# A change to a kernel

A Trainium2 kernel in Tile for eight cores. Each change is traced through the code before it is run; then its result is given, and at the end why.

## The inputs

From the reference program:

~~~python
kernel_name = 'mk_sandwich_d1_jaxref_r4_0dc602'
_drawn_inputs = setup_float32
def setup_float32(seed: int=0):
    np.random.seed(seed)
    _w = jnp.asarray
    def _L0_attn_setup():
        import jax, jax.numpy as jnp
        import numpy as np
        D_MODEL = 256
        NUM_HEADS = 16
        D_K = D_MODEL // NUM_HEADS
        B, S = (4, 512)
        key = jax.random.key(0)
        k1, k2, k3 = jax.random.split(key, 3)
        x = jax.random.normal(k1, (B, S, D_MODEL), dtype=jnp.float32)
        w_qkv = jax.random.normal(k2, (3, NUM_HEADS, D_K, D_MODEL), dtype=jnp.float32) / np.sqrt(D_MODEL)
        w_o = jax.random.normal(k3, (D_MODEL, D_MODEL), dtype=jnp.float32) / np.sqrt(D_MODEL)
        return {'x': x, 'w_qkv': w_qkv, 'w_o': w_o}
    _L0_attn_in = _L0_attn_setup()
    def _L0_ffn_setup():
        import jax, jax.numpy as jnp
        import numpy as np
        D_MODEL, D_FF, RANK = (256, 1024, 64)
        B, S = (4, 1024)
        key = jax.random.key(0)
        ks = jax.random.split(key, 7)
        return {'x': jax.random.normal(ks[0], (B, S, D_MODEL), dtype=jnp.float32), 'U1': jax.random.normal(ks[1], (D_MODEL, RANK), dtype=jnp.float32) * 0.02, 'V1': jax.random.normal(ks[2], (RANK, D_FF), dtype=jnp.float32) * 0.02, 'b1': jnp.zeros((D_FF,), dtype=jnp.float32), 'U2': jax.random.normal(ks[3], (D_FF, RANK), dtype=jnp.float32) * 0.02, 'V2': jax.random.normal(ks[4], (RANK, D_MODEL), dtype=jnp.float32) * 0.02, 'b2': jnp.zeros((D_MODEL,), dtype=jnp.float32)}
    _L0_ffn_in = _L0_ffn_setup()
    _d = {'L0_attn_x': _L0_attn_in['x'], 'L0_attn_w_qkv': _L0_attn_in['w_qkv'], 'L0_attn_w_o': _L0_attn_in['w_o'], 'L0_ffn_U1': _L0_ffn_in['U1'], 'L0_ffn_V1': _L0_ffn_in['V1'], 'L0_ffn_b1': _L0_ffn_in['b1'], 'L0_ffn_U2': _L0_ffn_in['U2'], 'L0_ffn_V2': _L0_ffn_in['V2'], 'L0_ffn_b2': _L0_ffn_in['b2']}
    _x0 = _d['L0_attn_x']
    _d['L0_attn_x'] = jax.random.normal(jax.random.fold_in(jax.random.key(0), 1), (8, 1024, 256), dtype=_x0.dtype)
    del _x0
    return _d
def setup_float32(seed=0):
    import zlib
    import numpy as np
    out = dict(_drawn_inputs(seed))
    spreads = {'L0_ffn_b1': (0.0, 0.1), 'L0_ffn_b2': (0.0, 0.1)}
    factors = {'L0_ffn_U1': 3.59, 'L0_ffn_V1': 3.605}
    for name, (base, spread) in spreads.items():
        noise = np.random.default_rng([zlib.crc32(name.encode()), seed]).standard_normal(out[name].shape)
        drawn = base * np.exp(spread * noise) if base else spread * noise
        out[name] = jnp.asarray(drawn.astype(out[name].dtype))
    for name, factor in factors.items():
        out[name] = (out[name] * factor).astype(out[name].dtype)
    return out
def setup_inputs():
    return {k: jnp.asarray(v).astype(jnp.bfloat16) for k, v in setup_float32(0).items()}
~~~

## The kernel

This version passes the check below.

~~~python
from contextlib import ExitStack
from concourse import mybir
from concourse.libnrt import ArmIdentity
from concourse.kernels.custom_comms.operand import get_peer_info
import concourse.bass as bass
from concourse.masks import make_identity
FP = mybir.dt.float32
BF = mybir.dt.bfloat16
AF = mybir.ActivationFunctionType
ALU = mybir.AluOpType
EPS = 1e-5
NCH = 4
CW = 256
def input_shard_spec():
    return {"L0_attn_x": (("core_a", "core_b", "hbm"), None, None)}
def kernel(tc, ins, outs):
    nc = tc.nc
    out = outs[0]
    x_d = ins["L0_attn_x"][0].rearrange("(c t p) m -> c p t m", c=NCH, p=128)
    wqkv_d = ins["L0_attn_w_qkv"].rearrange("q h k m -> (q h k) m").rearrange("(r p) m -> p r m", p=128)
    with tc.sbuf_pool(name="const", bufs=1) as cp, \
         tc.sbuf_pool(name="work", bufs=2) as wp, \
         tc.sbuf_pool(name="ptp", bufs=8) as ptp, tc.sbuf_pool(name="gsp", bufs=3) as gp_, \
         tc.psum_pool(name="psp", bufs=1) as psp:
        def bank(b, n=1, dt=FP):
            t = psp.tile([128, 512 * n], FP, name=f"bank{b}_{n}", offset=2048 * b)
            return t[:] if dt == FP else t[:].bitcast(dt)
        pair_n = [0]
        def pair():
            pair_n[0] += 1
            return 2 * ((pair_n[0] - 1) % 3)
        def ms(dt=FP):
            return bank(7, 1, dt)
        xs = [cp.tile([128, 2, 256], BF, name=f"x{c}") for c in range(NCH)]
        wq_sb = cp.tile([128, 6, 256], BF, name="wq_sb")
        wo_sb = cp.tile([128, 2, 256], BF, name="wo_sb")
        u1 = cp.tile([128, 2, 64], BF, name="u1")
        v1 = cp.tile([128, 1024], BF, name="v1")
        u2 = cp.tile([128, 8, 64], BF, name="u2")
        v2 = cp.tile([128, 256], BF, name="v2")
        v2c = cp.tile([128, 1, 256], BF, name="v2c")
        nc.sync.dma_start(out=xs[0][:], in_=x_d[0])
        nc.gpsimd.memset(v1[64:128, :], 0.0)
        nc.gpsimd.memset(v2[64:128, :], 0.0)
        nc.scalar.dma_start(out=wq_sb[:], in_=wqkv_d)
        for c in range(1, NCH):
            nc.sync.dma_start(out=xs[c][:], in_=x_d[c])
        nc.sync.dma_start(out=wo_sb[:], in_=ins["L0_attn_w_o"].rearrange("(r p) d -> p r d", p=128))
        nc.sync.dma_start(out=u1[:], in_=ins["L0_ffn_U1"].rearrange("(c p) r -> p c r", p=128))
        nc.sync.dma_start(out=v1[0:64, :], in_=ins["L0_ffn_V1"][:, :])
        nc.sync.dma_start(out=v1[64:65, :], in_=ins["L0_ffn_b1"][:].unsqueeze(0))
        nc.sync.dma_start(out=u2[:], in_=ins["L0_ffn_U2"].rearrange("(c p) r -> p c r", p=128))
        nc.sync.dma_start(out=v2[0:64, :], in_=ins["L0_ffn_V2"][:, :])
        nc.sync.dma_start(out=v2[64:65, :], in_=ins["L0_ffn_b2"][:].unsqueeze(0))
        warm = cp.tile([128, 512], BF, name="warm")
        ident = cp.tile([128, 128], BF, name="ident")
        nhalf = cp.tile([128, 2], FP, name="nhalf")
        par = cp.tile([128, 2], FP, name="par")
        wT = cp.tile([128, 3, 2, 256], BF, name="wT")
        woT = cp.tile([128, 2, 256], BF, name="woT")
        va = cp.tile([128, 8, 16, 17], BF, name="va")
        xT = [cp.tile([128, 2, CW], BF, name=f"xT{c}") for c in range(NCH)]
        qs = [cp.tile([128, 2, CW], BF, name=f"qs{c}") for c in range(NCH)]
        qp2 = [cp.tile([128, 2, 8, CW], BF, name=f"qp{c}") for c in range(2)]
        qp = [qp2[c % 2] for c in range(NCH)]
        kT = [cp.tile([128, 2, CW], BF, name=f"kT{c}") for c in range(NCH)]
        x1 = [cp.tile([128, 2, 256], FP, name=f"x1_{c}") for c in range(NCH)]
        res = [cp.tile([128, 256], BF, name=f"res{i}") for i in range(8)]
        pT1 = [cp.tile([128, CW], BF, name=f"pT1_{c}") for c in range(5)]
        qf = [cp.tile([128, 128], BF, name=f"qf{i}") for i in range(8)]
        every = [cp.tile([128, 8, 256], BF, name=f"ev{i}") for i in range(8)]
        def stats(src, tag, split=False):
            k = len(src)
            st = wp.tile([128, 2, 6], FP, name="st" + tag)
            mv = wp.tile([128, 2, 2], FP, name="mv" + tag)
            rs = wp.tile([128, 2], FP, name="rs" + tag)
            for t in range(k):
                nc.vector.bn_stats(st[:, t, :], src[t])
            def rest():
                for t in range(k):
                    nc.vector.bn_aggr(mv[:, t, :], st[:, t, :])
                ve = wp.tile([128, 2], FP, name="ve" + tag)
                nc.vector.tensor_scalar(ve[:, 0:k], mv[:, 0:k, 1], EPS, None, op0=ALU.add)
                nc.gpsimd.tensor_tensor(rs[:, 0:k], ve[:, 0:k], nhalf[:, 0:k], op=ALU.pow)
                return mv, rs
            return rest if split else rest()
        def ln_T(src, dst, tag, split=False):
            k = len(src)
            if split:
                rest = stats(src, tag, True)
                yield 0
                mv, rs = rest()
            else:
                mv, rs = stats(src, tag)
            yield 2
            xn = wp.tile([128, 2, 256], BF, name="xn" + tag)
            for t in range(k):
                nc.vector.tensor_scalar(xn[:, t, :], src[t], mv[:, t, 0:1], rs[:, t:t + 1],
                                        op0=ALU.subtract, op1=ALU.mult)
            yield 1
            to_T([xn[:, t, :] for t in range(k)], dst)
            yield 2
        def to_T(src, dst):
            k = len(src)
            ps = ms(BF)[:, 0:256 * k].rearrange("p (a q) -> p a q", a=2)
            for mc in range(2):
                for t in range(k):
                    nc.tensor.transpose(ps[:, mc, t * 128:(t + 1) * 128], src[t][:, mc * 128:(mc + 1) * 128], ident[:])
            nc.vector.tensor_copy(dst, ps)
        def wtrans(i):
            ps = bank(pair(), 1, BF)
            for r in range(2):
                for mc in range(2):
                    nc.tensor.transpose(ps[:, mc * 256 + r * 128:mc * 256 + r * 128 + 128],
                                        wq_sb[:, 2 * i + r, mc * 128:(mc + 1) * 128], ident[:])
            dst = wT[:, i, :, :].rearrange("p c d -> p (c d)")
            return lambda: nc.scalar.copy(dst, ps[:, 0:512])
        def pad_op(eng, c, s_, b, T):
            eng.tensor_scalar(qp[c][32 * s_:32 * s_ + 32, T, 2 * s_ + b, :], qs[c][32 * s_:32 * s_ + 32, T, :],
                              par[32 * s_:32 * s_ + 32, b:b + 1], None, op0=ALU.mult)
        def qk_mm(c, qk, T, dst):
            for mc in range(2):
                nc.tensor.matmul(dst, lhsT=wT[:, qk, mc, T * 128:(T + 1) * 128], rhs=xT[c][:, mc, :], start=(mc == 0), stop=(mc == 1))
        def prep0():
            src = [xs[0][:, t, :] for t in range(2)]
            mv, rs = stats(src, "z")
            yield
            xn = wp.tile([128, 2, 256], BF, name="xnz")
            for t in range(2):
                nc.vector.tensor_scalar(xn[:, t, :], src[t], mv[:, t, 0:1], rs[:, t:t + 1], op0=ALU.subtract, op1=ALU.mult)
            yield
            to_T([xn[:, t, :] for t in range(2)], xT[0][:])
            yield
            pb, pk = pair(), pair()
            q0, q1 = bank(pb)[:, 0:256], bank(pb + 1)[:, 0:256]
            k0, k1 = bank(pk)[:, 0:256], bank(pk + 1)[:, 0:256]
            qk_mm(0, 0, 0, q0)
            qk_mm(0, 1, 0, k0)
            qk_mm(0, 0, 1, q1)
            qk_mm(0, 1, 1, k1)
            nc.vector.tensor_copy(qs[0][:, 0, :], q0)
            nc.scalar.copy(kT[0][:, 0, :], k0)
            for j in range(8):
                if j < 6:
                    pad_op(nc.vector, 0, j // 2, j % 2, 0)
                else:
                    nc.scalar.activation(qp[0][96:128, 0, j, :], q0[96:128, :], AF.Copy, scale=par[96:128, j % 2:j % 2 + 1])
            nc.scalar.copy(kT[0][:, 1, :], k1)
            nc.vector.tensor_copy(qs[0][:, 1, :], q1)
            yield
            for j in range(8):
                pad_op(nc.vector, 0, j // 2, j % 2, 1)
                if j == 2:
                    yield
            yield
        def v_gen(c):
            ps = ms().rearrange("p (t d) -> p t d", t=2)
            for t in range(2):
                for mc in range(2):
                    nc.tensor.matmul(ps[:, t, :], lhsT=xT[c][:, mc, t * 128:(t + 1) * 128], rhs=wT[:, 2, mc, :],
                                     start=(mc == 0), stop=(mc == 1))
            nc.vector.tensor_copy(va[:, 2 * c:2 * c + 2, :, 0:16], ps.rearrange("p t (h d) -> p t h d", d=16))
            yield 2
        def prep(c):
            yield from ln_T([xs[c][:, t, :] for t in range(2)], xT[c], "a", c == 1)
            pb = pair()
            ps = [bank(pb + qk).rearrange("p (t q) -> p t q", t=2) for qk in range(2)]
            for T in range(2):
                qk_mm(c, 0, T, ps[0][:, T, :])
            nc.vector.tensor_copy(qs[c][:], ps[0])
            yield 1
            for T in range(2):
                qk_mm(c, 1, T, ps[1][:, T, :])
            nc.vector.tensor_copy(kT[c][:], ps[1])
            yield 1
            while c >= 2 and now[0] + 2 < last_S[2 * c - 3]:
                yield 1
            if c == 1:
                for s_ in range(4):
                    for b in range(2):
                        pad_op(nc.vector, c, s_, b, slice(0, 2))
            else:
                for h in range(8):
                    nc.sync.dma_start(out=qp[c][16 * h:16 * h + 16, :, h, :], in_=qs[c][16 * h:16 * h + 16, :, :])
            yield 1
            yield from v_gen(c)
        def wo_prep():
            ps = ms(BF)[:, 0:512].rearrange("p (a b) -> p a b", a=2)
            for r in range(2):
                for dc in range(2):
                    nc.tensor.transpose(ps[:, dc, r * 128:(r + 1) * 128], wo_sb[:, r, dc * 128:(dc + 1) * 128], ident[:])
            centre(woT, ps, 128, 2)
            yield 2
        def centre(dst, src, p, k):
            st = wp.tile([128, 2, 6], FP, name="stw")
            mv = wp.tile([128, 2, 2], FP, name="mvw")
            for j in range(k):
                nc.vector.bn_stats(st[0:p, j, :], src[:, j, :])
            for j in range(k):
                nc.vector.bn_aggr(mv[0:p, j, :], st[0:p, j, :])
            for j in range(k):
                nc.vector.tensor_scalar(dst[:, j, :], src[:, j, :], mv[0:p, j, 0:1], None, op0=ALU.subtract)
        def v2_prep():
            centre(v2c, v2[:].unsqueeze(1), 128, 1)
            yield 1
        units = [(0, 0, 0), (1, 0, 1), (1, 0, 0), (0, 1, 0), (1, 1, 1), (1, 1, 0)]
        for i in range(2, 8):
            units += [(i, 0, i), (i, 1, i)] + [(i, T, kb) for T in range(2) for kb in range(i)]
        N = len(units)
        a_order = [0, 3, 1, 2, 4, 5] + list(range(6, N))
        first_of, last_of, last_S = {}, {}, {}
        for n in a_order:
            first_of.setdefault(units[n][0], n)
            last_of[units[n][0]] = n
            last_S[units[n][0]] = max(n, last_S.get(units[n][0], 0))
        pieces = [(0, 1), (2, 3), (4, 5), (6,), (7,)]
        piece_of = {i: k for k, p in enumerate(pieces) for i in p}
        st_sc, st_pt, st_av, st_at = {}, {}, {}, {}
        def S(n):
            i, T, kb = units[n]
            sc = bank(pair(), 2).rearrange("p (h q) -> p h q", h=8)
            st_sc[n] = sc
            kk = kT[kb // 2][:, T, (kb % 2) * 128:(kb % 2) * 128 + 128]
            for b in range(2):
                nc.tensor.matmul(sc[:, 4 * b:4 * b + 4, :], lhsT=kk, rhs=qp[i // 2][:, T, 4 * b:4 * b + 4, (i % 2) * 128:(i % 2) * 128 + 128],
                                 start=True, stop=True)
        def E(n):
            i, T, kb = units[n]
            sc = st_sc.pop(n)
            pt = ptp.tile([128, 8, 128], BF, name="pt")
            st_pt[n] = pt
            nc.scalar.activation(pt[:], sc, AF.Exp, scale=0.25)
            if kb == i:
                nc.gpsimd.affine_select(out=pt[:], in_=pt[:], pattern=[[0, 8], [1, 128]],
                                        base=0, channel_multiplier=-1, compare_op=ALU.is_ge, fill=0.0)
        def A(n):
            i, T, kb = units[n]
            pt = st_pt.pop(n)
            first, last = n == first_of[i], n == last_of[i]
            if first:
                st_av[i] = bank(6)[:, 0:272].rearrange("p (h d) -> p h d", d=17)
            av = st_av[i]
            for hh in range(8):
                nc.tensor.matmul(av[:, T * 8 + hh, :], lhsT=pt[:, hh, :], rhs=va[:, kb, T * 8 + hh, :],
                                 start=(first and hh == 0), stop=last, skip_group_check=True)
            if last:
                p = piece_of[i]
                t = pieces[p].index(i)
                if t == 0:
                    st_at[p] = wp.tile([128, 2, 256], BF, name="at")
                rc = wp.tile([128, 16], FP, name="rc")
                nc.vector.reciprocal(rc[:], av[:, :, 16])
                nc.vector.tensor_tensor(st_at[p][:, t, :].rearrange("p (h d) -> p h d", d=16), av[:, :, 0:16],
                                        rc[:].unsqueeze(2).to_broadcast([128, 16, 16]), op=ALU.mult)
                if t == len(pieces[p]) - 1:
                    add(post(p), 0 if p == 4 else 2)
        def tok(tile_list, p):
            return [tile_list[i // 2][:, i % 2, :] for i in pieces[p]]
        def post(p):
            k = len(pieces[p])
            W = 128 * k
            at = st_at[p]
            nc.gpsimd.memset(pT1[p][64:128, 0:W], 1.0)
            for i in pieces[p]:
                nc.gpsimd.memset(qf[i][64:128, :], 1.0)
            aT = wp.tile([128, 2, CW], BF, name="aT")
            to_T([at[:, t, :] for t in range(k)], aT[:, :, 0:W])
            yield 2
            ps = ms().rearrange("p (t m) -> p t m", t=2)
            for t in range(k):
                for dc in range(2):
                    nc.tensor.matmul(ps[:, t, :], lhsT=aT[:, dc, t * 128:(t + 1) * 128], rhs=woT[:, dc, :],
                                     start=(dc == 0), stop=(dc == 1))
            mv, rs = stats([ps[:, t, :] for t in range(k)], "b")
            yield ("hold", 2)
            xr, x1r = tok(xs, p), tok(x1, p)
            for t in range(k):
                nc.vector.scalar_tensor_tensor(x1r[t], ps[:, t, :], rs[:, t:t + 1], xr[t], op0=ALU.mult, op1=ALU.add)
            yield 1
            hT = wp.tile([128, 2, CW], BF, name="hT")
            yield from ln_T(x1r, hT[:, :, 0:W], "c")
            pp = ms()[0:64, 0:W]
            for mc in range(2):
                nc.tensor.matmul(pp, lhsT=u1[:, mc, :], rhs=hT[:, mc, 0:W], start=(mc == 0), stop=(mc == 1))
            nc.vector.tensor_copy(pT1[p][0:64, 0:W], pp)
            yield 1
        gst, fst = {}, {}
        def H(i):
            ph = bank(pairH(i), 2)
            p = piece_of[i]
            o = 128 * pieces[p].index(i)
            for f in range(8):
                nc.tensor.matmul(ph[:, f * 128:(f + 1) * 128], lhsT=v1[:, f * 128:(f + 1) * 128], rhs=pT1[p][:, o:o + 128], start=True, stop=True)
            fst[i] = ph
        def G(i):
            gst[i] = gp_.tile([128, 8, 128], BF, name="gs")
            nc.scalar.activation(gst[i][:], fst[i].rearrange("p (f q) -> p f q", f=8), AF.Gelu_apprx_tanh)
        def Q(i):
            pq = bank(6)[0:64, 0:128]
            for f in range(8):
                nc.tensor.matmul(pq, lhsT=u2[:, f, :], rhs=gst[i][:, f, :], start=(f == 0), stop=(f == 7))
            nc.vector.tensor_copy(qf[i][0:64, :], pq)
        def F(i):
            ps = bank(hp[2] + i % 2)[:, 0:256]
            nc.tensor.matmul(ps, lhsT=qf[i][:], rhs=v2c[:, 0, :], start=True, stop=True)
            fst[i] = ps, stats([ps], f"d{i % 2}")[1]
        def O(i):
            ps, rs = fst[i]
            nc.vector.scalar_tensor_tensor(res[i][:], ps, rs[:, 0:1], x1[i // 2][:, i % 2, :], op0=ALU.mult, op1=ALU.add)
            send(i)
        def pairH(i):
            return hp[i % 2]
        bg = []
        now = [0]
        held = []
        def add(gen, d=0, front=False):
            e = [now[0] + d, gen]
            bg.insert(0, e) if front else bg.append(e)
            return e
        def advance(e):
            try:
                r = next(e[1])
            except StopIteration:
                if e in bg:
                    bg.remove(e)
                return False
            if isinstance(r, tuple):
                held.append(e)
                r = r[1]
            e[0] = now[0] + r
            return True
        def step(force=False):
            if held:
                if force or held[0][0] <= now[0]:
                    advance(held.pop())
                return
            for e in list(bg):
                if force or e[0] <= now[0]:
                    if advance(e):
                        if e in bg:
                            bg.remove(e)
                            bg.append(e)
                        return
        def finish(e):
            while held:
                advance(held.pop())
            while advance(e):
                while held:
                    advance(held.pop())
        with ExitStack() as tail, tc.manual_schedule(engines={mybir.EngineType.PE, mybir.EngineType.Activation, mybir.EngineType.DVE, mybir.EngineType.Pool}):
            nc.vector.memset(warm[:], 0.0)
            make_identity(nc, ident[:])
            nc.gpsimd.memset(nhalf[:], -0.5)
            nc.vector.memset(qp[0][:, 0, :, :], 0.0)
            nc.gpsimd.memset(qp[0][:, 1, :, :], 0.0)
            wps = bank(6)
            def heat(k):
                for _ in range(k):
                    nc.tensor.matmul(wps, lhsT=warm[:, 0:128], rhs=warm[:], start=True, stop=True)
            heat(9)
            nc.vector.tensor_reduce(par[:], ident[:].rearrange("p (s b d) -> p b s d", b=2, d=16), op=ALU.add, axis=mybir.AxisListType.XY)
            p0 = prep0()
            next(p0)
            wt = [wtrans(i) for i in range(3)]
            wt[0]()
            wt[1]()
            next(p0)
            pe = {1: add(prep(1))}
            step(True)
            next(p0)
            step(True)
            heat(2)
            next(p0)
            wt[2]()
            step(True)
            S(0)
            nc.gpsimd.memset(qp[1][:, 0, :, :], 0.0)
            next(p0)
            step(True)
            next(p0)
            nc.gpsimd.memset(va[:, :, :, 16:17], 1.0)
            nc.gpsimd.memset(qp[1][:, 1, :, :], 0.0)
            S(1)
            step(True)
            nxt = 0
            ready_av = 0
            for n in range(N):
                now[0] = n
                if n + 2 < N:
                    i2 = units[n + 2][0]
                    if n + 2 >= 6 and n + 2 == first_of[i2] and i2 % 2 == 0:
                        finish(pe[i2 // 2])
                    S(n + 2)
                E(n)
                for _ in range(2):
                    if nxt < N:
                        m = a_order[nxt]
                        i, T, kb = units[m]
                        if n < m + (3 if kb == i else 2) or (m == first_of[i] and n < ready_av):
                            break
                        A(m)
                        nxt += 1
                        if m == last_of[i]:
                            ready_av = n + 2
                if n == 2:
                    pe[2] = add(prep(2), 4)
                if n == 4:
                    add(wo_prep(), 2, True)
                if n == 24:
                    add(v2_prep(), 0)
                if n == 14:
                    pe[3] = add(prep(3), 0)
                if n == 0:
                    step(True)
                    step(True)
                    add(v_gen(0), 0, True)
                elif n < 6:
                    step(n < 3)
                else:
                    step()
            cc = tail.enter_context(tc.collective(replica_groups=[list(range(8))], shared_outs=[e[:] for e in every], sems=8))
            od = out.rearrange("r (i p) m -> i p r m", p=128)
            home = {ArmIdentity(k, n=128).logical: ArmIdentity(k, n=128).pa for k in range(128)}
            def send(i):
                for arm in tc.SwitchCoreId([mybir.EngineType.Pool, mybir.EngineType.SP], n=128):
                    rank = arm.logical % 8
                    base = arm.logical - rank
                    if rank != 0:
                        to = get_peer_info(arm.pa, home[base])
                        cc.remote_dma(every[i][:, rank, :], res[i][:], remote_sem=cc.sems[i], pid=to.peer_pid,
                                      routing_id=to.peer_routing_id, dma_engine_mask=to.peer_dma_mask)
                    else:
                        if i == 0:
                            cc.wait_entry_barrier(synchronizes=[])
                        inc = sum(bin(get_peer_info(home[base + r], arm.pa).peer_dma_mask).count("1") for r in range(1, 8))
                        cc.wait_inc(cc.sems[i], inc, acquire=[every[i][:]])
                        nc.sync.dma_start(out=od[i][:, 1:8, :], in_=every[i][:, 1:8, :])
                        nc.sync.dma_start(out=od[i][:, 0, :], in_=res[i][:])
            while bg:
                step(True)
            hp = [pair(), pair(), pair()]
            def heat2(k):
                ps = bank(hp[2])
                for _ in range(k):
                    nc.tensor.matmul(ps, lhsT=warm[:, 0:128], rhs=warm[:], start=True, stop=True)
            H(0)
            while nxt < N - 1:
                A(a_order[nxt])
                nxt += 1
            H(1)
            A(a_order[nxt])
            heat2(4)
            chain = bg.pop()[1]
            next(chain)
            heat2(2)
            for i in range(7):
                G(i)
                if i in (0, 2, 4, 5, 6):
                    next(chain)
                if i < 1:
                    heat2(2)
                Q(i)
                if i < 5:
                    H(i + 2)
                if i >= 1:
                    O(i - 1)
                F(i)
            for _ in chain:
                pass
            H(7)
            G(7)
            O(6)
            Q(7)
            F(7)
            O(7)
~~~

## The check

Each version is built for the chip and then run in the instruction-level simulator with its race detector on. The run must end, and the outputs must be finite and agree with the reference within bounds. A version can fail by a data race, a semaphore race, a deadlock, NaN or inf, wrong values, a read of memory that it has not written, or a refusal by the build. The simulator fills memory that was never written with NaN and refuses most reads of bytes that still belong to an earlier tile. Tile gives a tile its slot at its first write; tiles of one tag take their slots in the order in which the code first writes them, while other ready work may be reordered; a deadlock over slots is found when the kernel is built. The race detector takes semaphore waits and drains, with what follows from them, as order. Queue order serves between TensorE's matmuls and transposes, except in the row-tile case below; on another engine it does not order a compute instruction's write after an earlier compute instruction's read, whatever the distance. It also counts as data races, when nothing orders them, two engines on one PSUM bank and 32-partition quadrant, reads included; two matmuls from different row tiles of one tiling mode into one bank and quadrant; and two Pool instructions in which different Q7 cores both read or both write the same 16 partitions, the cores being counted from each operand's start partition. A wait on an engine's compute instruction covers its earlier compute instructions. Most reads of SBUF or PSUM bytes last written under another tensor's name are refused, padding included.

## Change 1, to the kernel above

~~~diff
--- before.py
+++ after.py
@@ -88,11 +88,11 @@
             k = len(src)
             if split:
                 rest = stats(src, tag, True)
-                yield 0
+                yield -1
                 mv, rs = rest()
             else:
                 mv, rs = stats(src, tag)
-            yield 2
+            yield -2
             xn = wp.tile([128, 2, 256], BF, name="xn" + tag)
             for t in range(k):
                 nc.vector.tensor_scalar(xn[:, t, :], src[t], mv[:, t, 0:1], rs[:, t:t + 1],
@@ -172,9 +172,9 @@
             for T in range(2):
                 qk_mm(c, 1, T, ps[1][:, T, :])
             nc.vector.tensor_copy(kT[c][:], ps[1])
-            yield 1
+            yield -1
             while c >= 2 and now[0] + 2 < last_S[2 * c - 3]:
-                yield 1
+                yield -1
             if c == 1:
                 for s_ in range(4):
                     for b in range(2):
@@ -247,7 +247,7 @@
                 p = piece_of[i]
                 t = pieces[p].index(i)
                 if t == 0:
-                    st_at[p] = wp.tile([128, 2, 256], BF, name="at")
+                    st_at[p] = wp.tile([128, 2, 256], BF, name=f"at{p}")
                 rc = wp.tile([128, 16], FP, name="rc")
                 nc.vector.reciprocal(rc[:], av[:, :, 16])
                 nc.vector.tensor_tensor(st_at[p][:, t, :].rearrange("p (h d) -> p h d", d=16), av[:, :, 0:16],
@@ -272,11 +272,11 @@
                     nc.tensor.matmul(ps[:, t, :], lhsT=aT[:, dc, t * 128:(t + 1) * 128], rhs=woT[:, dc, :],
                                      start=(dc == 0), stop=(dc == 1))
             mv, rs = stats([ps[:, t, :] for t in range(k)], "b")
-            yield ("hold", 2)
+            yield ("hold", -2)
             xr, x1r = tok(xs, p), tok(x1, p)
             for t in range(k):
                 nc.vector.scalar_tensor_tensor(x1r[t], ps[:, t, :], rs[:, t:t + 1], xr[t], op0=ALU.mult, op1=ALU.add)
-            yield 1
+            yield -1
             hT = wp.tile([128, 2, CW], BF, name="hT")
             yield from ln_T(x1r, hT[:, :, 0:W], "c")
             pp = ms()[0:64, 0:W]
@@ -313,8 +313,8 @@
         bg = []
         now = [0]
         held = []
-        def add(gen, d=0, front=False):
-            e = [now[0] + d, gen]
+        def add(gen, d=0, front=False, pe=True):
+            e = [now[0] + d, gen, pe]
             bg.insert(0, e) if front else bg.append(e)
             return e
         def advance(e):
@@ -327,19 +327,15 @@
             if isinstance(r, tuple):
                 held.append(e)
                 r = r[1]
-            e[0] = now[0] + r
+            e[0] = now[0] + abs(r)
+            e[2] = r > 0
             return True
-        def step(force=False):
-            if held:
-                if force or held[0][0] <= now[0]:
-                    advance(held.pop())
-                return
-            for e in list(bg):
-                if force or e[0] <= now[0]:
+        def step(force=False, pe=True):
+            for e in held or list(bg):
+                if force or e[0] <= now[0] and (pe or not e[2]):
+                    if e in held:
+                        held.remove(e)
                     if advance(e):
-                        if e in bg:
-                            bg.remove(e)
-                            bg.append(e)
                         return
         def finish(e):
             while held:
@@ -365,7 +361,7 @@
             wt[0]()
             wt[1]()
             next(p0)
-            pe = {1: add(prep(1))}
+            pe = {1: add(prep(1), 0, False, False)}
             step(True)
             next(p0)
             step(True)
@@ -402,22 +398,22 @@
                         nxt += 1
                         if m == last_of[i]:
                             ready_av = n + 2
-                if n == 2:
-                    pe[2] = add(prep(2), 4)
-                if n == 4:
-                    add(wo_prep(), 2, True)
-                if n == 24:
-                    add(v2_prep(), 0)
-                if n == 14:
-                    pe[3] = add(prep(3), 0)
+                if n == 3:
+                    pe[2] = add(prep(2), 0, True, False)
+                if n == 12:
+                    add(wo_prep(), 0)
+                if n == 44:
+                    add(v2_prep(), 0, False, False)
+                if n == 18:
+                    pe[3] = add(prep(3), 0, True, False)
                 if n == 0:
                     step(True)
                     step(True)
                     add(v_gen(0), 0, True)
-                elif n < 6:
-                    step(n < 3)
-                else:
-                    step()
+                elif n == 1:
+                    step(True)
+                elif n >= 4:
+                    step(pe=n % 2 == 0 or n >= 42)
             cc = tail.enter_context(tc.collective(replica_groups=[list(range(8))], shared_outs=[e[:] for e in every], sems=8))
             od = out.rearrange("r (i p) m -> i p r m", p=128)
             home = {ArmIdentity(k, n=128).logical: ArmIdentity(k, n=128).pa for k in range(128)}
~~~

### Trace

1. The hunks, in order.
 - `ln_T`: `yield 0` and `yield 2` become `yield -1` and `yield -2`.
 - `prep`: the yield after the k copy and the one in the qp guard loop become `-1`.
 - `A`: the tag `at` becomes `at{p}`, five tags in the `work` pool.
 - `post`: `("hold", 2)` becomes `("hold", -2)`, and the next `yield 1` becomes `-1`.
 - `add`: an entry is now `[due, gen, pe]`, with `pe` True by default.
 - `advance`: the due time uses `abs(r)`, and `e[2] = r > 0`.
 - `step`: a pe filter is added and the rotation of `bg` to its end is gone.
 - `pe[1]` is added with pe False.
 - Main loop: prep(2) joins at n=3 in front, wo_prep at n=12 at the back, v2_prep at n=44 at the back and prep(3) at n=18 in front. No step runs at n=2 or n=3. From n=4 there is one step per trip, and pe work is allowed only on even n or from n=42.

2. Space for `at{p}`. One tile is 2*256*2 = 1024 bytes per partition. Five tags with bufs=2 take 10 KiB instead of 2 KiB. The const pool comes to about 98 KiB (`every` 32 KiB, `qp2` 16 KiB), ptp to 16 KiB and gsp to 6 KiB, with a few tens of KiB for work. The Trainium skill gives about 208 KiB usable per partition, so this closes.

3. prep(1) at the start. Five forced steps before the loop emit stats, the rest of stats, xn, to_T and q. The two at n=0 emit k and the pads. `add(v_gen(0), 0, True)` then goes in front, and the forced step at n=1 emits v_gen(0). A(0) is emitted at n=3 at the earliest, so `va` for block 0 is written first. At n=4, n+2=6 equals `first_of[2]`, and `finish(pe[1])` emits v_gen(1) before S(6). No read of `va` comes early here.

4. The A timeline, which fixes when `post` entries join. `a_order` starts 0, 3, 1, 2, 4, 5.
 - A(0) is diagonal and goes at n=3.
 - A(3) is diagonal and goes at n=6. It is the last of tile 0, so `ready_av` = 8.
 - A(1) is the first of tile 1 and waits for n=8; A(2) goes with it.
 - A(4) and A(5) go at n=9. A(5) is the last of tile 1.
 At n=9 `add(post(p), 0 if p == 4 else 2)` therefore appends post(0), with due 11 and pe True.

5. The bg list by hand. At n=3 it is [prep2, v_gen0, prep1]; prep1 leaves at n=4. post(0) joins at n=9, and `if n == 12: add(wo_prep(), 0)` appends behind it. The list is then [prep2, v_gen0, post0, wo_prep]. With no rotation this order holds.

6. prep(2) trips.
 - n=4: stats, `yield -2`, due 6.
 - n=6: xn, due 7, pe True.
 - n=8: to_T, due 10.
 - n=10: q, due 11.
 - n=12: k, `yield -1`, due 13, pe False.
 - n=13: the guard tests 15 < `last_S[1]` = 5, which is false, so the qp DMAs go out; due 14.
 - n=14: v_gen(2), due 16.
 Its `pair()` is taken at n=10. S(13) and S(14) take the other two pairs before the k matmul at n=12, so the rotation has not come back to prep's pair. That closes.

7. Is qp reused too soon? prep(2) writes `qp2[0]` at n=13, after S(5), the last S of tile 1. The first S of tile 4 is unit 20, at n=18. The writes come after the old reads and before the new ones in program order, so Tile's tracking has the right edges. This closes.

8. n=16. prep2 is exhausted, `advance` returns False and the loop goes on. v_gen0 is exhausted too. post0, due 11, then runs its first stage: the memsets of `pT1` and `qf`, and to_T into `aT`. It yields 2, so due 18 with pe True, and step returns. wo_prep was behind it and has not run.

9. Can wo_prep run while post0 waits? At n=17, `step(pe=n % 2 == 0 or n >= 42)` passes pe False, and wo_prep's e[2] is True, so `(pe or not e[2])` refuses it. At n=18 post0 is due again and still stands in front of wo_prep. So whenever pe work is allowed, post0 is eligible first.

10. n=18 adds prep(3) in front, giving [prep3, post0, wo_prep]. Its trips:
 - n=18 stats, due 20; n=20 xn; n=22 to_T, due 24.
 - n=24 q; n=26 k, due 27, pe False.
 - n=27: the guard tests 29 < `last_S[3]` = 19, which is false, so the DMAs go out.
 - n=28: v_gen(3), due 30.
 Every even trip goes to prep3, and the odd ones refuse pe entries. post(1) joins at n=21 behind wo_prep. `finish(pe[2])` at n=18 finds an exhausted generator and touches neither post0 nor wo_prep.

11. n=30. prep3 is exhausted and falls through. post0, due 18, resumes after its `yield 2` and emits `nc.tensor.matmul(ps[:, t, :], lhsT=aT[:, dc, t * 128:(t + 1) * 128], rhs=woT[:, dc, :], ...)`. Who has written `woT`? Its only writer is `centre(woT, ps, 128, 2)` in `wo_prep`. No DMA or memset names `woT`; the DMA fills `wo_sb`. wo_prep has had no trip, so the matmul is emitted before any write of its operand.

12. Could Tile reorder the write ahead of the read? Dependencies follow the order in which the code emits accesses, and PE and DVE are in `manual_schedule`. The later write of `woT` becomes a write after a read, not the producer. The read precedes it in every schedule.

13. The held path. After its second stage post0 is in `held` with pe False and due 32. `for e in held or list(bg)` then sees only post0, so bank 7 is safe until the `scalar_tensor_tensor`. wo_prep is blocked meanwhile. That confirms the finding.

14. Remaining places. `while bg: step(True)` drains everything before the tail, so `bg.pop()` is post(4). v2_prep, added at n=44, is also drained before F reads `v2c`. Neither adds a fault.

15. Weighing. The certain fault is post(0)'s output projection reading `woT` before wo_prep has written it, at n=30 in program order. The bytes have no earlier writer in the kernel, so the simulator should meet an unwritten read, whose NaN would otherwise spread into `x1`. A refusal during the build over the unwritten tile is the lesser possibility. The forecast is a read of memory never written.

Verdict before the run: it reads memory that it has not written, or goes out of bounds (chance of passing: 3 in 100).

### Result

The version read memory that it had not written, or went out of bounds.

~~~text
concourse.bass_interp.WorkerFailure: Worker process crashed during simulation: 1 (exit code 1), 2 (exit code 1), 3 (exit code 1), 4 (exit code 1), 5 (exit code 1), 6 (exit code 1), 7 (exit code 1), 8 (exit code 1)
Worker 1 raised RuntimeError: Attempt to read data for sbuf tensor woT_139 (id: 22) accessed memory that's uninitialized
(The other workers' errors are in this exception's `raised`, and on stderr.)
~~~

## Trying a fix

Step 11 found this fault. `woT_139` in Worker 1's message is the `woT` it names, read at n=30. The repair must give `wo_prep` a trip before that. Entering it with pe False makes n=15 available, leaving `prep(2)` undisturbed.

~~~diff
--- before.py
+++ after.py
@@ -402,5 +402,5 @@
                     pe[2] = add(prep(2), 0, True, False)
                 if n == 12:
-                    add(wo_prep(), 0)
+                    add(wo_prep(), 0, False, False)
                 if n == 44:
                     add(v2_prep(), 0, False, False)
~~~

At n=12, 13 and 14 `prep(2)` keeps its trips. At n=15 it is not due, `post(0)` is refused, and `wo_prep` runs, with its bank 7 copy emitted whole, before `post(0)` starts at n=16. No pair is touched, so the k matmul stays at n=12. The remaining risk is a fault in the interleaved later `post` stages or their two-slot tags, hidden so far; by hand at most two `aT` tiles are live. Chance of passing: 88 in 100.

The patched version passed the check.

The run confirms that `wo_prep`, entered with pe False, runs soon enough for every read of `woT`; no later fault showed in the simulator, and the patched version was not run on a chip. The patch cures the fault and undoes no hunk. It gives up one point of the parity rule: four TensorE transposes now go out on an odd trip, n=15. "Bank 7 copy" in the forecast is really `centre`, which subtracts a mean while it writes `woT`.

## Why change 1 failed

The deciding rule is Tile's: a read gets its data from a write emitted before it. Here the list order with the pe filter fixes the emission. A write emitted later cannot supply that read.

Before the change, `wo_prep` joined in front at n=4 and was due at n=6, before post(0) existed.

A chip would be harmed too: the code has the output projection consume leftover SBUF bytes as weights (not run).

The trace in hindsight. The forecast before the change's run was right. Steps 5, 8, 9, 10 and 11 decided it, and a recount of their trips agrees. The result settles step 15's remaining doubt between a simulator refusal and a build refusal: the worker raised the error during simulation. The patched version passed with only the entry's pe flag and its explicit `front` default changed, which bears out the filter reading of step 9.

To carry over. When a change removes round-robin rotation from a hand-written work queue, or moves a one-time producer within it, walk the queue trip by trip and confirm that the producer is emitted before its first consumer.
